# A change to a kernel

A Trainium2 kernel in raw Bass. Each change is traced through the code before it is run; then its result is given, and at the end why.

## The inputs

The reference program's inputs, by name, type and shape:

~~~text
x: float32 [4, 1024, 512]
ctx_1024: float32 [4, 1024, 512]
L0_xattn_Wq: float32 [512, 512]
L0_xattn_Wk: float32 [512, 512]
L0_xattn_Wv: float32 [512, 512]
L0_xattn_bv: float32 [512]
L0_xattn_Wo: float32 [512, 512]
L0_xattn_bo: float32 [512]
L0_ffn_controller: float32 [512, 32, 4]
L0_ffn_f1: float32 [512, 32, 4, 32]
L0_ffn_bias: float32 [32, 4, 32]
L0_ffn_f2: float32 [32, 4, 32, 512]
~~~

## The kernel

This version passes the check below. Parts that the changes do not touch are left out, as marked.

~~~python
from contextlib import ExitStack
import concourse.bass as bass
from concourse import mybir
F32 = mybir.dt.float32
F32R = mybir.dt.float32r
BF16 = mybir.dt.bfloat16
ALU = mybir.AluOpType
ACT = mybir.ActivationFunctionType
AX = mybir.AxisListType
P = 128
B, S, D = 4, 1024, 512
H, HD = 16, 32
HG = 4
NG = H // HG
T = B * S
CH = 512
NCH = T // CH
KD = D // P
TT = CH // P
E, ES = 32, 4
NE = E * ES
F = 32
GT = E
NGR = T // GT
E4 = NE // 4
EPS = 1e-5
SCALE = float(HD) ** -0.5
MASKED = -1e30
class Plan:
    pass
def scratch(nc):
    m = Plan()
    m.q_hi = nc.dram_tensor("q_hi", (NG, P, T), F32).ap()
    m.q_lo = nc.dram_tensor("q_lo", (NG, P, T), F32).ap()
    m.k_hi = nc.dram_tensor("k_hi", (NG, P, T), F32).ap()
    m.k_lo = nc.dram_tensor("k_lo", (NG, P, T), F32).ap()
    m.v = nc.dram_tensor("v_rows", (T, D), F32).ap()
    m.o = nc.dram_tensor("o_t", (NG, P, T), F32).ap()
    m.pick = nc.dram_tensor("pick_rows", (T // P, NE, P), F32).ap()
    m.x2 = nc.dram_tensor("x_mid", (T, D), F32).ap()
# ... lines 41 to 43 left out
def project(nc, a, m):
    with ExitStack() as ctx:
        def sb(name, shape, dt):
            return ctx.enter_context(nc.sbuf_tensor(name, shape, dt))
        def sem(name):
            return ctx.enter_context(nc.semaphore(name))
# ... lines 50 to 75 left out
        bank = ctx.enter_context(nc.psum_tensor("p1_bank", [P, 8, 512], F32))
        W_ORDER = (1, 2, 0)
# ... lines 78 to 99 left out
        GPC = 16
        APC = 12
        CHAIN = 8
        with nc.Block() as block:
            @block.sync
            def _(sp):
                sp.dma_start(x_in[:], xr[0]).then_inc(x_loaded, 16)
                sp.dma_start(ident[:], a.ident).then_inc(consts_in, 16)
                sp.dma_start(bv_row[:], a.bv.unsqueeze(0).broadcast_to([P, D])).then_inc(consts_in, 16)
                sp.dma_start(c_in[:], cr[0]).then_inc(c_loaded, 16)
                for i in W_ORDER:
                    w = (a.wq_t, a.wk_t, a.wv_t)[i]
                    sp.dma_start(w_raw[:, i], w.rearrange("(k p) n -> p k n", p=P)).then_inc(w_in[i], 16)
                def body(c, last):
                    cur, nxt = held(sp, c), held(sp, c + 1)
                    x_free, k_done = held(sp, c * TT + TT), held(sp, c * GPC + 8)
                    v_done, q_done = held(sp, c * GPC + 12), held(sp, c * GPC + 16)
                    if not last:
                        sp.wait_ge(xn_ready, x_free)
                        sp.dma_start(x_in[:], xr[nxt]).then_inc(x_loaded, 16)
                        sp.wait_ge(c_lo_done, nxt)
                        sp.dma_start(c_in[:], cr[nxt]).then_inc(c_loaded, 16)
                    sp.wait_ge(lo_done, k_done)
                    sp.dma_start(by_chunk["k_hi"][cur], k_hi[:].bitcast(F32)).then_inc(k_stored, 16)
                    sp.dma_start(by_chunk["k_lo"][cur], k_lo[:].bitcast(F32)).then_inc(k_stored, 16)
                    sp.wait_ge(lo_done, v_done)
                    sp.dma_start(vr[cur], v_out[:]).then_inc(v_stored, 16)
                    sp.wait_ge(lo_done, q_done)
                    sp.dma_start(by_chunk["q_hi"][cur], q_hi[:].bitcast(F32)).then_inc(q_stored, 16)
                    sp.dma_start(by_chunk["q_lo"][cur], q_lo[:].bitcast(F32)).then_inc(q_stored, 16)
                with sp.Fori(0, NCH - 1) as c:
                    body(c, False)
                body(NCH - 1, True)
                sp.wait_ge(k_stored, 32 * NCH)
                sp.wait_ge(v_stored, 16 * NCH)
                sp.wait_ge(q_stored, 32 * NCH)
            @block.scalar
            def _(act):
                def weight_hi(n):
                    i = W_ORDER[n]
                    act.wait_ge(w_in[i], 16)
                    act.copy(w_hi[:, i], w_raw[:, i]).then_inc(w_hi_done, 1)
                def next_chunk_sd(c):
                    act.wait_ge(chain, c * CHAIN + 3)
                    act.activation(sd[:], ve[:], ACT.Sqrt).then_inc(sd_ready, 1)
                def next_chunk_hi(c, first):
                    act.wait_ge(c_loaded, 16 * c + 16)
                    if not first:
                        act.wait_ge(filled, (c - 1) * GPC + 12)
                    act.copy(c_hi[:], c_in[:]).then_inc(c_hi_done, 1)
                next_chunk_sd(0)
                next_chunk_hi(0, True)
                weight_hi(0)
                def body(c, first, last):
                    for k in range(KD):
                        act.wait_ge(filled, c * GPC + k + 1)
                        act.copy(t_hi[:, k], bank[:, k]).then_inc(hi_done, 1)
                    if first:
                        weight_hi(1)
                        weight_hi(2)
                    for g in range(NG):
                        act.wait_ge(filled, c * GPC + 4 + g + 1)
                        if not first and g == 0:
                            act.wait_ge(k_stored, 32 * c)
                        act.copy(k_hi[:, g], bank[:, 4 + g]).then_inc(hi_done, 1)
                    if not last:
                        next_chunk_sd(c + 1)
                        next_chunk_hi(c + 1, False)
                    for g in range(NG):
                        act.wait_ge(filled, c * GPC + 12 + g + 1)
                        if not first and g == 0:
                            act.wait_ge(q_stored, 32 * c)
                        act.copy(q_hi[:, g], bank[:, 4 + g]).then_inc(hi_done, 1)
                body(0, True, False)
                with act.Fori(1, NCH - 1) as c:
                    body(c, False, False)
                body(NCH - 1, False, True)
            @block.vector
            def _(dve):
                def link(c, n, ins):
                    ins.then_inc(chain, 1)
                    dve.wait_ge(chain, c * CHAIN + n)
                def ln_rstd(c, n):
                    dve.wait_ge(sd_ready, c + 1)
                    link(c, n, dve.reciprocal(r0[:], sd[:]))
                    link(c, n + 1, dve.tensor_tensor(r1[:], r0[:], r0[:], ALU.mult))
                    link(c, n + 2, dve.tensor_tensor(r2[:], r1[:], ve[:], ALU.mult))
                    link(c, n + 3, dve.tensor_scalar(r1[:], r2[:], -0.5, 1.5, ALU.mult, ALU.add))
                    link(c, n + 4, dve.tensor_tensor(rstd[:], r0[:], r1[:], ALU.mult))
                def ln_apply(c, t, first):
                    if not first and t == 0:
                        dve.wait_ge(filled, (c - 1) * GPC + 4)
                    dve.tensor_scalar(xn[:, t], x_in[:, t], mv[:, t, 0:1], rstd[:, t:t + 1],
                                      ALU.subtract, ALU.mult).then_inc(xn_ready, 1)
                def ctx_lo(c, first):
                    dve.wait_ge(c_hi_done, c + 1)
                    dve.tensor_tensor(c_lo[:], c_in[:], c_hi[:].bitcast(F32), ALU.subtract).then_inc(c_lo_done, 1)
                def stats_all(c):
                    dve.wait_ge(x_loaded, 16 * c + 16)
                    for t in range(TT):
                        ins = dve.bn_stats(stats[:, t], x_in[:, t])
                    link(c, 1, ins)
                    dve.memset(gate[:], 0.0)
                    for t in range(TT):
                        ins = dve.bn_aggr(mv[:, t], stats[:, t])
                    link(c, 2, ins)
                    link(c, 3, dve.tensor_scalar(ve[:], mv[:, :, 1], EPS, None, ALU.add))
                stats_all(0)
                ln_rstd(0, 4)
                for t in range(TT):
                    ln_apply(0, t, True)
                ctx_lo(0, True)
                def weight_lo(n):
                    i = W_ORDER[n]
                    dve.wait_ge(w_hi_done, n + 1)
                    dve.tensor_tensor(w_lo[:, i], w_raw[:, i], w_hi[:, i].bitcast(F32),
                                      ALU.subtract).then_inc(w_lo_done, 1)
                weight_lo(0)
                def body(c, first, last):
                    for k in range(KD):
                        dve.wait_ge(hi_done, c * APC + k + 1)
                        dve.tensor_tensor(t_lo[:, k], bank[:, k], t_hi[:, k].bitcast(F32),
                                          ALU.subtract).then_inc(lo_done, 1)
                    if first:
                        dve.wait_ge(consts_in, 32)
                        weight_lo(1)
                        weight_lo(2)
                    for g in range(NG):
                        dve.wait_ge(hi_done, c * APC + 4 + g + 1)
                        dve.tensor_tensor(k_lo[:, g], bank[:, 4 + g], k_hi[:, g].bitcast(F32),
                                          ALU.subtract).then_inc(lo_done, 1)
                    if not last:
                        stats_all(c + 1)
                    for t in range(TT):
                        dve.wait_ge(filled, c * GPC + 8 + t + 1)
                        if not first and t == 0:
                            dve.wait_ge(v_stored, 16 * c)
                        dve.tensor_tensor(v_out[:, t], bank[:, t], bv_row[:], ALU.add).then_inc(lo_done, 1)
                        if not last and t == 0:
                            ln_rstd(c + 1, 4)
                        if not last:
                            ln_apply(c + 1, t, False)
                    if not last:
                        ctx_lo(c + 1, False)
                    for g in range(NG):
                        dve.wait_ge(hi_done, c * APC + 8 + g + 1)
                        dve.tensor_tensor(q_lo[:, g], bank[:, 4 + g], q_hi[:, g].bitcast(F32),
                                          ALU.subtract).then_inc(lo_done, 1)
                body(0, True, False)
                with dve.Fori(1, NCH - 1) as c:
                    body(c, False, False)
                body(NCH - 1, False, True)
            @block.tensor
            def _(pe):
                pe.wait_ge(consts_in, 32)
                def split_product(out, lhs, rhs):
                    for k in range(KD):
                        (lh, ll), (rh, rl) = lhs(k), rhs(k)
                        pe.matmul(out, lh, rh, start=(k == 0), stop=False)
                        pe.matmul(out, lh, rl, start=False, stop=False)
                        mm = pe.matmul(out, ll, rh, start=False, stop=(k == KD - 1))
                    mm.then_inc(filled, 1)
                def body(c, first):
                    pe.wait_ge(xn_ready, c * TT + TT)
                    for k in range(KD):
                        if not first:
                            pe.wait_ge(lo_done, (c - 1) * GPC + 8 + k + 1)
                        for t in range(TT):
                            mm = pe.transpose(bank[:, k, t * P:(t + 1) * P], xn[:, t, k * P:(k + 1) * P], ident[:])
                        mm.then_inc(filled, 1)
                    pe.wait_ge(c_lo_done, c + 1)
                    if first:
                        pe.wait_ge(w_lo_done, 1)
                    for g in range(NG):
                        if not first:
                            pe.wait_ge(lo_done, (c - 1) * GPC + 12 + g + 1)
                        split_product(bank[:, 4 + g],
                                      lambda k: [w[:, 1, k, g * P:(g + 1) * P] for w in (w_hi, w_lo)],
                                      lambda k: [c_hi[:, k], c_lo[:, k]])
                    if first:
                        pe.wait_ge(w_lo_done, 2)
                    for t in range(TT):
                        pe.wait_ge(lo_done, c * GPC + t + 1)
                        split_product(bank[:, t],
                                      lambda k: [x[:, k, t * P:(t + 1) * P] for x in (c_hi, c_lo)],
                                      lambda k: [w_hi[:, 2, k], w_lo[:, 2, k]])
                    if first:
                        pe.wait_ge(w_lo_done, 3)
                    for g in range(NG):
                        pe.wait_ge(lo_done, c * GPC + 4 + g + 1)
                        split_product(bank[:, 4 + g],
                                      lambda k: [w[:, 0, k, g * P:(g + 1) * P] for w in (w_hi, w_lo)],
                                      lambda k: [t_hi[:, k], t_lo[:, k]])
                body(0, True)
                with pe.Fori(1, NCH) as c:
                    body(c, False)
def attend(nc, a, m):
    NIT = B * NG
    ST = S // P
    SLOTS = 3
    R = 3 * HD
    STEPS = [(0, 0), (0, 3), (0, 1), (0, 2)] + [(1, j) for j in (4, 0, 5, 1, 6, 2, 7, 3)]
    NS = len(STEPS)
    WIDTH = [CH * (sh + 1) - max(CH * sh, P * j) for sh, j in STEPS]
    DIAG = [k for k, (sh, j) in enumerate(STEPS) if P * j >= CH * sh]
    CHUNKS = []
    for h in range(HG):
        for i in range(ST):
            if i >= 4:
                CHUNKS.append((h, i, 0, CH, False))
            t0 = CH * (i // 4)
            CHUNKS.append((h, i, t0, (i + 1) * P - t0, True))
    NC = len(CHUNKS)
    MAX_STEPS = 9
    LOADS = 7 * 16
    DUE = [NC * sum(WIDTH[:k]) // sum(WIDTH[:MAX_STEPS]) for k in range(MAX_STEPS + 1)]
    RP = 8
    RW = CH // RP
    AFTER = {6 + 3 * q: q for q in range(RP)}
    with ExitStack() as ctx:
        def sb(name, shape, dt):
            return ctx.enter_context(nc.sbuf_tensor(name, shape, dt))
        def sem(name):
            return ctx.enter_context(nc.semaphore(name))
        ks = [sb(f"k_stack{i}", [P, HG, S], F32R) for i in range(SLOTS)]
        qs = [sb(f"q_stack{i}", [P, HG, S], F32R) for i in range(SLOTS)]
        vt = [sb(f"v_tile{i}", [P, ST, P], F32) for i in range(SLOTS)]
        pt = sb("p_t", [P, 2, HG, CH], F32)
        mask_f = sb("mask_f", [P, 2, P], F32)
        mask_st = sb("mask_st", [P, 2, P], BF16)
        ident = sb("ident2", [P, P], F32)
        ident_b = sb("ident_b", [P, P], BF16)
        ones = sb("ones", [P, HD], F32)
        mx_a = sb("mx_a", [P, HG * ST], F32)
        mx_b = sb("mx_b", [P, HG * ST], F32)
        mx = sb("mx", [P, HG * ST], F32)
        m_row = sb("m_row", [HG * ST, P], F32R)
        o_sb = sb("o_sb", [P, 2, CH], F32)
        d_sb = sb("d_sb", [P, 2, CH], F32)
        r_sb = sb("r_sb", [P, 2, CH], F32)
        o_n = sb("o_n", [P, 2, CH], F32)
        bank = ctx.enter_context(nc.psum_tensor("p2_bank", [P, 8, 512], F32))
        MX, OB, DB = 4, 6, 7
        const_in = sem("const_in")
        const_ready = sem("const_ready")
        loaded = [sem(f"loaded{i}") for i in range(SLOTS)]
        scored = sem("scored")
        exp_done = sem("exp_done")
        masked = sem("masked")
        step_done = sem("step_done")
        mx_filled = sem("mx_filled")
        mx_read = sem("mx_read")
        mx_ready = sem("mx_ready")
        mx_turned = sem("mx_turned")
        m_row_ready = sem("m_row_ready")
        m_placed = sem("m_placed")
        o_read = sem("o_read")
        inverted = sem("inverted")
        divided = sem("divided")
        o_stored = [sem(f"o_stored{i}") for i in range(2)]
        def load(eng, it, slot):
            b, g = it // NG, it % NG
            for stack, parts in ((ks[slot], (m.k_hi, m.k_lo, m.k_hi)), (qs[slot], (m.q_hi, m.q_hi, m.q_lo))):
                for r, part in enumerate(parts):
                    src = part.rearrange("g (h p) (b s) -> b g p h s", p=HD, b=B)[b, g]
                    eng.dma_start(stack[r * HD:(r + 1) * HD].bitcast(F32), src).then_inc(loaded[slot], 16)
            src = m.v.rearrange("(b t p) (g n) -> b g p t n", b=B, p=P, g=NG)[b, g]
            eng.dma_start(vt[slot][:], src).then_inc(loaded[slot], 16)
        with nc.Block() as block:
            @block.sync
            def _(sp):
                sp.dma_start(mask_f[:], a.mask_st.rearrange("v s t -> s v t")).then_inc(const_in, 16)
                sp.dma_start(ident[:], a.ident).then_inc(const_in, 16)
                load(sp, 0, 0)
                load(sp, 1, 1)
                def place_max(it, slot):
                    sp.wait_ge(m_row_ready, it)
                    sp.dma_start(qs[slot][R:R + 1].rearrange("p h s -> p (h s)").bitcast(F32),
                                 m_row[:].bitcast(F32)).then_inc(m_placed, 16)
                def store(it, half, n):
                    sp.wait_ge(divided, n)
                    sp.dma_start(m.o.rearrange("g p (b s) -> b g p s", b=B)[it // NG, it % NG][:, half * CH:(half + 1) * CH],
                                 o_n[:, half]).then_inc(o_stored[half], 16)
                def body(it, slot, first, last, more):
                    prev = held(sp, it - 1)
                    ahead = held(sp, it + 2)
                    steps, two_it = held(sp, it * NS), held(sp, it * 2)
                    this_half, place_at = held(sp, it * 2 - 1), held(sp, it + 2)
                    if more:
                        if not first:
                            sp.wait_ge(step_done, steps)
                        load(sp, ahead, (slot + 2) % SLOTS)
                    if not first:
                        store(prev, 0, this_half)
                        store(prev, 1, two_it)
                    if not last:
                        place_max(place_at, (slot + 1) % SLOTS)
                place_max(1, 0)
                body(0, 0, True, False, True)
                with sp.Fori(0, (NIT - 4) // SLOTS) as g:
                    for u in range(SLOTS):
                        body(g * SLOTS + (1 + u), (1 + u) % SLOTS, False, False, True)
                for it in range(NIT - 3, NIT):
                    body(it, it % SLOTS, False, it == NIT - 1, it + 2 < NIT)
                store(NIT - 1, 0, 2 * NIT - 1)
                store(NIT - 1, 1, 2 * NIT)
                for half in range(2):
                    sp.wait_ge(o_stored[half], 16 * NIT)
            @block.gpsimd
            def _(pool):
                pool.wait_ge(const_in, 32)
                pool.tensor_copy(ident_b[:], ident[:]).then_inc(const_ready, 1)
                pool.tensor_copy(mask_st[:], mask_f[:]).then_inc(const_ready, 1)
                def mask(it, k):
                    first_tile = STEPS[k][1] == 0
                    e0 = ident[:, 0:1]
                    for h in range(HG):
                        pool.wait_ge(exp_done, (it * NS + k) * HG + h + 1)
                        pool.tensor_tensor(pt[:, k % 2, h, 0:1], e0, e0, ALU.mult if first_tile else ALU.subtract)
                        part = pt[:, k % 2, h, 1:P]
                        pool.affine_select(part, part, [[1, P - 1]], ALU.is_ge, 0.0, base=0,
                                           channel_multiplier=-1).then_inc(masked, 1)
                def divide(it, half, first):
                    pool.wait_ge(inverted, (it * 2 + half) * RP + RP)
                    if not first:
                        pool.wait_ge(o_stored[half], it * 16)
                    pool.tensor_tensor(o_n[:, half], o_sb[:, half], r_sb[:, half], ALU.mult).then_inc(divided, 1)
                def body(it, first, second):
                    for k in DIAG:
                        mask(it, k)
                        if k == 0 and not first:
                            divide(it - 1, 0, second)
                        if k == 8 and not first:
                            divide(it - 1, 1, second)
                body(0, True, False)
                body(1, False, True)
                with pool.Fori(2, NIT) as it:
                    body(it, False, False)
                divide(NIT - 1, 0, False)
                divide(NIT - 1, 1, False)
            @block.vector
            def _(dve):
                dve.memset(ones[:], 1.0).then_inc(const_ready, 1)
                dve.memset(mx_b[:], -3e38).then_inc(const_ready, 1)
                for i in range(SLOTS):
                    dve.memset(ks[i][R:R + 1].bitcast(F32), 1.0).then_inc(const_ready, 1)
                dve.wait_ge(const_ready, 7)
                def invert(hf, half, q, first):
                    if q == 0:
                        dve.wait_ge(o_read, hf * 2 + 2)
                        if not first:
                            dve.wait_ge(divided, hf - 1)
                    dve.reciprocal(r_sb[:, half, q * RW:(q + 1) * RW], d_sb[:, half, q * RW:(q + 1) * RW]
                                   ).then_inc(inverted, 1)
                def maxima(it, first, older, older_first):
                    for n, (h, i, t0, w, diag) in enumerate(CHUNKS):
                        if n == 0 and not first:
                            dve.wait_ge(mx_ready, it)
                        dve.wait_ge(mx_filled, it * NC + n + 1)
                        to = mx_a if t0 == 0 else mx_b
                        dve.tensor_reduce(to[:, h * ST + i:h * ST + i + 1], bank[:, MX + n % 2, 0:w], AX.X,
                                          ALU.max).then_inc(mx_read, 1)
                        if n in AFTER and older:
                            invert(it * 2 - 3, 1, AFTER[n], older_first)
                    dve.wait_ge(mx_read, it * NC + NC)
                    if not first:
                        dve.wait_ge(mx_turned, it)
                    dve.tensor_tensor(mx[:], mx_a[:], mx_b[:], ALU.max).then_inc(mx_ready, 1)
                    if not first:
                        for q in range(RP):
                            invert(it * 2 - 2, 0, q, not older)
                maxima(0, True, False, False)
                maxima(1, False, False, False)
                maxima(2, False, True, True)
                with dve.Fori(3, NIT) as it:
                    maxima(it, False, True, False)
                for hf in range(2 * NIT - 3, 2 * NIT):
                    for q in range(RP):
                        invert(hf, hf % 2, q, False)
            @block.scalar
            def _(act):
                def negate(it, first):
                    act.wait_ge(mx_turned, it + 1)
                    if not first:
                        act.wait_ge(m_placed, it * 16)
                    act.activation(m_row[:], bank[0:HG * ST, MX, 0:P], ACT.Copy, scale=-1.0).then_inc(m_row_ready, 1)
                def take(it, half, first):
                    act.wait_ge(step_done, it * NS + (4 if half == 0 else NS))
                    if not first:
                        act.wait_ge(divided, it * 2 + half - 1)
                    act.copy(o_sb[:, half], bank[:, OB]).then_inc(o_read, 1)
                    act.copy(d_sb[:, half], bank[:, DB]).then_inc(o_read, 1)
                def body(it, first, last):
                    for k, (sh, j) in enumerate(STEPS):
                        w = CH * (sh + 1) - max(CH * sh, P * j)
                        for h in range(HG):
                            act.wait_ge(scored, (it * NS + k) * HG + h + 1)
                            if h == 0 and not (first and k < 2):
                                act.wait_ge(step_done, it * NS + k - 1)
                            act.activation(pt[:, k % 2, h, 0:w], bank[:, h, 0:w], ACT.Exp,
                                           scale=SCALE).then_inc(exp_done, 1)
                        if k == 0 and not first:
                            take(it - 1, 1, False) if not isinstance(it, int) or it > 1 else take(0, 1, True)
                        if k == 4:
                            take(it, 0, first)
                        if k == MAX_STEPS and not last:
                            negate(it + 1, False)
                negate(0, True)
                body(0, True, False)
                body(1, False, False)
                with act.Fori(2, NIT - 1) as it:
                    body(it, False, False)
                body(NIT - 1, False, True)
                take(NIT - 1, 1, False)
            @block.tensor
            def _(pe):
                pe.wait_ge(const_ready, 7)
                def chunk(it, n, slot, first):
                    h, i, t0, w, diag = CHUNKS[n]
                    if n == 0 and not first:
                        pe.wait_ge(m_row_ready, it)
                    if not (first and n < 2):
                        pe.wait_ge(mx_read, it * NC + n - 1)
                    out = bank[:, MX + n % 2, 0:w]
                    mm = pe.matmul(out, qs[slot][0:R, h, i * P:(i + 1) * P], ks[slot][0:R, h, t0:t0 + w],
                                   start=True, stop=not diag)
                    if diag:
                        mm = pe.matmul(bank[:, MX + n % 2, w - P:w], ident_b[:], mask_st[:, 1 if i == 0 else 0],
                                       start=False, stop=True)
                    mm.then_inc(mx_filled, 1)
                def turn(it):
                    pe.wait_ge(mx_ready, it + 1)
                    pe.transpose(bank[0:HG * ST, MX, 0:P], mx[:], ident[:]).then_inc(mx_turned, 1)
                def scores(it, k, slot, first, heads):
                    sh, j = STEPS[k]
                    s0 = max(CH * sh, P * j)
                    w = CH * (sh + 1) - s0
                    if k == 0 and heads[0] == 0:
                        pe.wait_ge(m_placed, it * 16 + 16)
                    for h in heads:
                        if not (first and k == 0):
                            pe.wait_ge(exp_done, (it * NS + k - 1) * HG + h + 1)
                        pe.matmul(bank[:, h, 0:w], ks[slot][0:R + 1, h, j * P:(j + 1) * P],
                                  qs[slot][0:R + 1, h, s0:s0 + w], start=True, stop=True).then_inc(scored, 1)
                def values(it, k, slot, first):
                    sh, j = STEPS[k]
                    s0 = max(CH * sh, P * j)
                    w = CH * (sh + 1) - s0
                    c0 = s0 - CH * sh
                    if k in (0, 4) and not (first and k == 0):
                        pe.wait_ge(o_read, (it * 2 + sh) * 2)
                    for h in range(HG):
                        if k in DIAG:
                            pe.wait_ge(masked, (it * len(DIAG) + DIAG.index(k)) * HG + h + 1)
                        else:
                            pe.wait_ge(exp_done, (it * NS + k) * HG + h + 1)
                        pe.matmul(bank[h * HD:(h + 1) * HD, OB, c0:c0 + w], vt[slot][:, j, h * HD:(h + 1) * HD],
                                  pt[:, k % 2, h, 0:w], start=(k in (0, 4)), stop=(k in (3, NS - 1)),
                                  tile_position=(0, h * HD), skip_group_check=True)
                def sums(k):
                    sh, j = STEPS[k]
                    c0 = max(0, P * j - CH * sh)
                    w = CH - c0
                    for h in range(HG):
                        mm = pe.matmul(bank[h * HD:(h + 1) * HD, DB, c0:c0 + w], ones[:],
                                       pt[:, k % 2, h, 0:w], start=(k in (0, 4)), stop=(k in (3, NS - 1)),
                                       tile_position=(0, h * HD), skip_group_check=True)
                    mm.then_inc(step_done, 1)
                def body(it, slot, first, last, load_count):
                    nslot = (slot + 1) % SLOTS
                    for k in range(NS):
                        due = []
                        if not last:
                            if k == 0:
                                pe.wait_ge(loaded[nslot], load_count)
                            if k < MAX_STEPS:
                                due = list(range(DUE[k], DUE[k + 1]))
                        def some(parts_left):
                            for _ in range(-(-len(due) // parts_left)):
                                chunk(it + 1, due.pop(0), nslot, False)
                        nxt = (it, k + 1, slot) if k < NS - 1 else None if last else (it + 1, 0, nslot)
                        if nxt:
                            scores(*nxt, False, (0, 1))
                        some(4)
                        if nxt:
                            scores(*nxt, False, (2, 3))
                        if k == MAX_STEPS and not last:
                            turn(it + 1)
                        some(3)
                        values(it, k, slot, first)
                        some(2)
                        sums(k)
                        some(1)
                pe.wait_ge(loaded[0], LOADS)
                for n in range(NC):
                    chunk(0, n, 0, True)
                turn(0)
                scores(0, 0, 0, True, range(HG))
                body(0, 0, True, False, LOADS)
                with pe.Fori(0, (NIT - 4) // SLOTS) as g:
                    for u in range(SLOTS):
                        body(g * SLOTS + (1 + u), (1 + u) % SLOTS, False, False,
                             (g + (2 + u) // SLOTS + 1) * LOADS)
                for it in range(NIT - 3, NIT):
                    body(it, it % SLOTS, False, it == NIT - 1, ((it + 1) // SLOTS + 1) * LOADS)
def dispatch(nc, a, m, inner):
    NT = S // P
    GB = S // GT
    GQ = P // GT
    CHAIN = 7
    with ExitStack() as ctx:
        def sb(name, shape, dt):
            return ctx.enter_context(nc.sbuf_tensor(name, shape, dt))
        def sem(name):
            return ctx.enter_context(nc.semaphore(name))
        f1 = sb("f1_sb", [P, KD, NE * F], F32)
        disp = sb("disp_t", [P, KD, NE, GB], F32)
        wo_raw = disp[:, 0, 0:NE // 2].rearrange("p e g -> p (e g)").rearrange("p (k n) -> p k n", k=KD)
        wo_hi = sb("wo_hi", [P, KD, D], F32R)
        wo_lo = sb("wo_lo", [P, KD, D], F32R)
        ctl = sb("ctl", [P, KD, NE], F32)
        bo_row = sb("bo_row", [P, D], F32)
        bias = sb("bias_sb", [P, E4], F32)
        ident = sb("ident3", [P, P], F32)
        tie = sb("tie", [P, GT], F32)
        blocks = sb("blocks3", [P, GQ], F32)
        o_raw = sb("o_raw", [P, 2, KD, P], F32)
        o_hi = sb("o_hi", [P, 2, KD, P], F32R)
        o_lo = sb("o_lo", [P, 2, KD, P], F32R)
        xb = sb("xb", [P, 2, D], F32)
        x2 = sb("x2", [P, 2, D], F32)
        xn = sb("xn3", [P, D], F32)
        xn_hi = sb("xn_hi", [P, 2, D], F32R)
        xn_lo = sb("xn_lo", [P, 2, D], F32R)
        xn_t = sb("xn_t", [P, 2, KD, P], F32)
        stats = sb("stats3", [P, 6], F32)
        mv = sb("mv3", [P, 2], F32)
        ve = sb("ve3", [P, 1], F32)
        sd = sb("sd3", [P, 1], F32)
        r0 = sb("r03", [P, 1], F32)
        r1 = sb("r13", [P, 1], F32)
        rstd = sb("rstd3", [P, 1], F32)
        gate = sb("gate3", [P, 1], F32)
        logits = sb("logits", [P, P], F32)
        best = sb("best", [P, GQ], F32)
        pick_t = sb("pick_t", [P, 2, P], F32)
        pick = sb("pick", [P, 2, GQ, NE], F32R)
        bank = ctx.enter_context(nc.psum_tensor("p3_bank", [P, 8, 512], F32))
        A, TB, LB, DB, EB, FB = 0, 2, 3, 4, 5, (7, 4)
        const_in = sem("c3_in")
        f1_in = sem("f1_in")
        wo_split = sem("wo_split")
        o_loaded = [sem(f"o_loaded{i}") for i in range(2)]
        x_loaded = [sem(f"x3_loaded{i}") for i in range(2)]
        x2_stored = [sem(f"x2_stored{i}") for i in range(2)]
        pick_stored = [sem(f"pick_stored{i}") for i in range(2)]
        o_hi_done = sem("o_hi_done")
        o_lo_done = sem("o_lo_done")
        xb_done = sem("xb_done")
        attended = sem("attended")
        x2_done = sem("x2_done")
        chain = sem("chain3")
        sd_done = sem("sd3_done")
        xn_done = sem("xn3_done")
        xn_hi_done = sem("xn3_hi_done")
        xn_lo_done = sem("xn3_lo_done")
        turned = sem("turned")
        xn_t_done = sem("xn_t_done")
        routed = sem("routed")
        tie_done = sem("tie_done")
        best_done = sem("best_done")
        pick_t_done = sem("pick_t_done")
        pick_turned = sem("pick_turned")
        pick_done = sem("pick_done")
        gathered = sem("gathered")
        taken_a = sem("taken_a")
        taken_v = sem("taken_v")
        hidden = sem("hidden")
        biased = sem("biased")
        relued = sem("relued")
        o_src = m.o.rearrange("g p (i s) -> i p g s", s=P)
        x_src = a.x.rearrange("b s d -> (b s) d").rearrange("(i p) d -> i p d", p=P)
        x2_dst = m.x2.rearrange("(i p) d -> i p d", p=P)
        with nc.Block() as block:
            @block.sync
            def _(sp):
                for dst, src in ((wo_raw, a.wo_t.rearrange("(k p) n -> p k n", p=P)),
                                 (ident[:], a.ident), (ctl[:], a.controller.rearrange("(k p) n -> p k n", p=P)),
                                 (bo_row[:], a.bo.unsqueeze(0).broadcast_to([P, D])),
                                 (tie[:], a.tie_row.unsqueeze(0).broadcast_to([P, GT])),
                                 (blocks[:], a.block_cols), (bias[:], a.bias_col)):
                    sp.dma_start(dst, src).then_inc(const_in, 16)
                def load(i, n, first):
                    tile, free = held(sp, i), held(sp, i - 1)
                    if not (first and n < 2):
                        sp.wait_ge(o_lo_done, free)
                    sp.dma_start(o_raw[:, n % 2], o_src[tile]).then_inc(o_loaded[n % 2], 16)
                    if not (first and n < 2):
                        sp.wait_ge(x2_done, free)
                    sp.dma_start(xb[:, n % 2], x_src[tile]).then_inc(x_loaded[n % 2], 16)
                load(0, 0, True)
                load(1, 1, True)
                sp.dma_start(f1[:], a.f1.rearrange("(k p) n -> p k n", p=P)).then_inc(f1_in, 16)
                for n in range(2, NT):
                    load(n, n, True)
                with sp.Fori(1, B) as b:
                    for n in range(NT):
                        load(b * NT + n, n, False)
            def stages(b, n):
                known = isinstance(b, int)
                return (not (known and b == B), not (known and b == 0 and n < 1) and not (known and b == B and n > 0),
                        not (known and b == 0 and n < 2))
            @block.gpsimd
            def _(pool):
                pool.wait_ge(const_in, 16 * 7)
                def o_part(b, n):
                    pool.wait_ge(o_hi_done, b * NT + n + 1)
                    pool.tensor_tensor(o_lo[:, n % 2], o_raw[:, n % 2], o_hi[:, n % 2].bitcast(F32),
                                       ALU.subtract).then_inc(o_lo_done, 1)
                def x_part(b, n):
                    pool.wait_ge(x_loaded[n % 2], (b * (NT // 2) + n // 2) * 16 + 16)
                    pool.tensor_tensor(xb[:, n % 2], xb[:, n % 2], bo_row[:], ALU.add).then_inc(xb_done, 1)
                def body(b, first, last):
                    for n in range(NT):
                        i = b * NT + n
                        if n < NT - 1 or not last:
                            o_part(b + (n + 1) // NT, (n + 1) % NT)
                            x_part(b + (n + 1) // NT, (n + 1) % NT)
                        pool.wait_ge(xn_hi_done, i + 1)
                        if not (first and n < 2):
                            pool.wait_ge(gathered, (i - 1) * KD)
                        pool.tensor_tensor(xn_lo[:, n % 2], xn[:], xn_hi[:, n % 2].bitcast(F32),
                                           ALU.subtract).then_inc(xn_lo_done, 1)
                o_part(0, 0)
                x_part(0, 0)
                body(0, True, False)
                with pool.Fori(1, B - 1) as b:
                    body(b, False, False)
                body(B - 1, False, True)
            @block.scalar
            def _(act):
                act.wait_ge(const_in, 16 * 7)
                act.copy(wo_hi[:], wo_raw).then_inc(wo_split, 1)
                def o_part(b, n, first):
                    act.wait_ge(o_loaded[n % 2], (b * (NT // 2) + n // 2) * 16 + 16)
                    if not (first and n < 2):
                        act.wait_ge(attended, b * NT + n - 1)
                    act.copy(o_hi[:, n % 2], o_raw[:, n % 2]).then_inc(o_hi_done, 1)
                def take(b, n, k):
                    act.wait_ge(gathered, (b * NT + n - 2) * KD + k + 1)
                    if n == 2 and k == 0 and not (isinstance(b, int) and b == 0):
                        act.wait_ge(hidden, b * 2)
                    to = (n - 2) % NT
                    act.copy(disp[:, k, :, to * GQ:(to + 1) * GQ].rearrange("p e g -> p g e"),
                             bank[:, EB + k % 2].rearrange("p (g e) -> p g e", g=GQ)).then_inc(taken_a, 1)
                def slot(b, n, first, last):
                    i = b * NT + n
                    head, middle, tail = stages(b, n)
                    if head and not (last and n == NT - 1):
                        o_part(b + (n + 1) // NT, (n + 1) % NT, first and n < 1)
                    if middle:
                        act.wait_ge(turned, i)
                        if not (first and n < 3):
                            act.wait_ge(routed, i - 2)
                        act.copy(xn_t[:, (n - 1) % 2], bank[:, TB]).then_inc(xn_t_done, 1)
                    if tail:
                        take(b, n, 0)
                    if head:
                        act.wait_ge(chain, i * CHAIN + 3)
                        act.activation(sd[:], ve[:], ACT.Sqrt).then_inc(sd_done, 1)
                    if tail:
                        take(b, n, 2)
                        take(b, n, 3)
                        act.dma_start(m.pick[i - 2], pick_t[:, n % 2]).then_inc(pick_stored[n % 2], 16)
                    if head:
                        act.dma_start(x2_dst[i], x2[:, n % 2]).then_inc(x2_stored[n % 2], 16)
                        act.wait_ge(xn_done, i + 1)
                        if not (first and n < 2):
                            act.wait_ge(gathered, (i - 1) * KD)
                        act.copy(xn_hi[:, n % 2], xn[:]).then_inc(xn_hi_done, 1)
                o_part(0, 0, True)
                for n in range(NT):
                    slot(0, n, True, False)
                with act.Fori(1, B - 1) as b:
                    for n in range(NT):
                        slot(b, n, False, False)
                for n in range(NT):
                    slot(B - 1, n, False, True)
                for n in range(2):
                    slot(B, n, False, True)
                for u in range(2):
                    act.wait_ge(x2_stored[u], 16 * B * NT // 2)
                    act.wait_ge(pick_stored[u], 16 * B * NT // 2)
# ... lines 793 to 880 left out
            def _(pe):
                pe.wait_ge(wo_split, 2)
                def project_out(n, ks):
                    for k in ks:
                        oh, ol = o_hi[:, n % 2, k], o_lo[:, n % 2, k]
                        pe.matmul(bank[:, A + n % 2], oh, wo_hi[:, k], start=(k == 0), stop=False)
                        pe.matmul(bank[:, A + n % 2], oh, wo_lo[:, k], start=False, stop=False)
                        mm = pe.matmul(bank[:, A + n % 2], ol, wo_hi[:, k], start=False, stop=(k == KD - 1))
                    return mm
                def gather(i, n, first, ks):
                    for k in ks:
                        oldest = first and n == 2
                        if k == 0 and not oldest:
# ... lines 894 to 966 left out
def expand(nc, a, m, inner):
    GB = S // GT
    NT = S // P
    GQ = P // GT
    RING = 4
    STAGE = 8
    AHEAD = 3
    COMBINE = 5
    NDMA = 16
    with ExitStack() as ctx:
        def sb(name, shape, dt):
            return ctx.enter_context(nc.sbuf_tensor(name, shape, dt))
        def sem(name):
            return ctx.enter_context(nc.semaphore(name))
# ... lines 981 to 991 left out
        bank = ctx.enter_context(nc.psum_tensor("p4_bank", [P, 8, 512], F32))
# ... lines 993 to 1014 left out
        JL = E4 // NDMA
        with nc.Block() as block:
            @block.sync
            def _(sp):
                sp.dma_start(blocks[:], a.block_cols).then_inc(c_in, 16)
                def load(i):
                    sp.dma_start(f2[:, i * JL:(i + 1) * JL], a.f2[:, i * JL:(i + 1) * JL]).then_inc(f2_in[i], 16)
                for i in range(4):
                    load(i)
                def results(b):
                    for n in range(0, NT, 2):
                        cur, done = held(sp, b - 1), held(sp, (b - 1) * NT + n + 2)
                        sp.wait_ge(added, done)
                        sp.dma_start(o_dst[cur][:, n:n + 2], x2[:, n:n + 2]).then_inc(stored, 16)
                def move(b, first):
                    base, cur = held(sp, b * (E4 // 2)), held(sp, b)
                    all_stored = held(sp, b * (NT // 2) * 16)
                    for j in range(E4):
                        sp.wait_ge((staged_a, staged_v)[j % 2], base + j // 2 + 1)
                        sp.dma_start(y[j::E4], stage[:, j % STAGE]).then_inc(moved[j % STAGE], 16)
                        if first and j % JL == 1 and j // JL + 4 < NDMA:
                            load(j // JL + 4)
                        if j == E4 // 2 - 2:
                            sp.dma_start(pick[:], p_src[cur]).then_inc(pick_in, 16)
                            if not first:
                                sp.wait_ge(stored, all_stored)
                        if j >= E4 // 2 and j % 2 == 0:
                            n = (j - E4 // 2) // 2
                            sp.dma_start(x2[:, n], x2_src[cur][:, n]).then_inc(x_in, 16)
                move(0, True)
                with sp.Fori(1, B) as b:
                    results(b)
                    move(b, False)
                results(B)
                sp.wait_ge(stored, B * (NT // 2) * 16)
            @block.gpsimd
            def _(pool):
                pool.wait_ge(c_in, 16)
                def prepare(b, j, first):
                    if j % 2 == 0:
                        if j == 0:
                            pool.wait_ge(in_lo_done, b + 1)
                        if not (first and j < 4):
                            pool.wait_ge(made, b * E4 + j - 2)
                        src = values[:, b, j:j + 2].unsqueeze(2).broadcast_to([P, 2, 4, GB])
                        pool.tensor_tensor(d_lo[:, j // 2 % 2], src,
                                           blocks[:].unsqueeze(1).unsqueeze(3).broadcast_to([P, 2, 4, GB]),
                                           ALU.mult).then_inc(d_lo_done, 1)
                    else:
                        pool.wait_ge(w_hi_done, b * E4 + j + 1)
                        pool.tensor_tensor(w_lo[:, j % RING], f2[:, j], w_hi[:, j % RING].bitcast(F32),
                                           ALU.subtract).then_inc(w_lo_p, 1)
                for j in range(E4):
                    prepare(0, j, True)
                with pool.Fori(1, B) as b:
                    for j in range(E4):
                        prepare(b, j, False)
            @block.scalar
            def _(act):
                def prepare(b, j, first):
                    if j == 0:
                        if not first:
                            act.wait_ge(d_hi_done, b * (E4 // 2))
                            act.wait_ge(in_lo_done, b)
                        act.copy(in_hi[:], values[:, b]).then_inc(in_hi_done, 1)
                    if first and j % JL == 0:
                        act.wait_ge(f2_in[j // JL], 16)
                    if not (first and j < RING):
                        act.wait_ge(made, b * E4 + j - RING + 1)
                        if j % 2 == 0:
                            act.wait_ge(w_lo_v, b * (E4 // 2) + j // 2 - 1)
                        else:
                            act.wait_ge(w_lo_p, b * (E4 // 2) + j // 2 - 1)
                    act.copy(w_hi[:, j % RING], f2[:, j]).then_inc(w_hi_done, 1)
                def body(b, first, last):
                    for j in range(E4):
                        nj = j + AHEAD
                        if nj < E4:
                            prepare(b, nj, first)
                        elif not last:
                            prepare(b + 1, nj - E4, False)
                        if j % 2 == 0:
                            act.wait_ge(made, b * E4 + j + 1)
                            if not (first and j < STAGE):
                                act.wait_ge(moved[j % STAGE], (b * (E4 // STAGE) + j // STAGE) * 16)
                            act.copy(stage[:, j % STAGE], bank[:, j % RING]).then_inc(staged_a, 1)
                for j in range(AHEAD):
                    prepare(0, j, True)
                body(0, True, False)
                with act.Fori(1, B - 1) as b:
                    body(b, False, False)
                body(B - 1, False, True)
            @block.vector
            def _(dve):
                dve.wait_ge(c_in, 16)
                def prepare(b, j, first):
                    if j % 2 == 0:
                        if j == 0:
                            dve.wait_ge(in_hi_done, b + 1)
                            dve.tensor_tensor(values[:, b], values[:, b], in_hi[:].bitcast(F32),
                                              ALU.subtract).then_inc(in_lo_done, 1)
                        if not (first and j < 4):
                            dve.wait_ge(made, b * E4 + j - 2)
                        src = in_hi[:, j:j + 2].bitcast(F32).unsqueeze(2).broadcast_to([P, 2, 4, GB])
                        dve.tensor_tensor(d_hi[:, j // 2 % 2], src,
                                          blocks[:].unsqueeze(1).unsqueeze(3).broadcast_to([P, 2, 4, GB]),
                                          ALU.mult).then_inc(d_hi_done, 1)
                        dve.wait_ge(w_hi_done, b * E4 + j + 1)
                        dve.tensor_tensor(w_lo[:, j % RING], f2[:, j], w_hi[:, j % RING].bitcast(F32),
                                          ALU.subtract).then_inc(w_lo_v, 1)
                def add(b):
                    dve.wait_ge(x_in, b * NT * 16)
                    for n in range(NT):
                        dve.wait_ge(summed, (b - 1) * NT + n + 1)
                        dve.tensor_tensor(x2[:, n], bank[:, RING + n % RING], x2[:, n], ALU.add).then_inc(added, 1)
                def body(b, first, last):
                    for j in range(E4):
                        nj = j + AHEAD
                        if nj < E4:
                            prepare(b, nj, first)
                        elif not last:
                            prepare(b + 1, nj - E4, False)
                        if j % 2 == 1:
                            dve.wait_ge(made, b * E4 + j + 1)
                            if not (first and j < STAGE):
                                dve.wait_ge(moved[j % STAGE], (b * (E4 // STAGE) + j // STAGE) * 16)
                            dve.tensor_copy(stage[:, j % STAGE], bank[:, j % RING]).then_inc(staged_v, 1)
                        if j == COMBINE and not first:
                            add(b)
                for j in range(AHEAD):
                    prepare(0, j, True)
                body(0, True, False)
                with dve.Fori(1, B - 1) as b:
                    body(b, False, False)
                body(B - 1, False, True)
                add(B)
            @block.tensor
            def _(pe):
                def make(b, j, first):
                    if j % 2 == 0:
                        pe.wait_ge(d_hi_done, b * (E4 // 2) + j // 2 + 1)
                        pe.wait_ge(d_lo_done, b * (E4 // 2) + j // 2 + 1)
                        pe.wait_ge(w_lo_v, b * (E4 // 2) + j // 2 + 1)
                    else:
                        pe.wait_ge(w_lo_p, b * (E4 // 2) + j // 2 + 1)
                    if not (first and j < RING):
                        pe.wait_ge((staged_a, staged_v)[j % 2], b * (E4 // 2) + j // 2 - 1)
                    to, r = bank[:, j % RING], j % RING
                    dh, dl = (d[:, j // 2 % 2, j % 2].rearrange("p q g -> p (q g)") for d in (d_hi, d_lo))
                    pe.matmul(to, dh, w_hi[:, r], start=True, stop=False)
                    pe.matmul(to, dh, w_lo[:, r], start=False, stop=False)
                    pe.matmul(to, dl, w_hi[:, r], start=False, stop=True).then_inc(made, 1)
                def combine(b, oldest):
                    pe.wait_ge(pick_in, b * 16)
                    for u in range(STAGE):
                        pe.wait_ge(moved[u], b * (E4 // STAGE) * 16)
                    for n in range(NT):
                        if not (oldest and n < RING):
                            pe.wait_ge(added, (b - 1) * NT + n - RING + 1)
                        for g in range(GQ):
                            mm = pe.matmul(bank[g * GT:(g + 1) * GT, RING + n % RING],
                                           pick[:, n, g * GT:(g + 1) * GT], y[:, n * GQ + g],
                                           start=True, stop=True, tile_position=(0, g * GT))
                        mm.then_inc(summed, 1)
                def body(b, first):
                    for j in range(E4):
                        make(b, j, first)
                        if j == COMBINE and not first:
                            combine(b, isinstance(b, int) and b == 1)
                body(0, True)
                body(1, False)
                with pe.Fori(2, B) as b:
                    body(b, False)
                combine(B, False)
def build(nc, a, m, phases=(1, 2, 3, 4)):
# ... lines 1190 to 1193 left out
    with nc.sbuf_tensor("inner", [P, E4, NGR], F32) as inner:
# ... lines 1195 to 1226 left out
def kernel(**inputs):
# ... lines 1228 to 1232 left out
    for name, x in layout(**inputs).items():
        arrays["in_" + name] = x
        a.__dict__[name] = nc.dram_tensor("in_" + name, x.shape, mybir.dt.from_np(x.dtype), kind="ExternalInput").ap()
    a.out = nc.dram_tensor("out", (B, S, D), F32, kind="ExternalOutput").ap()
# ... lines 1237 to 1240 left out
~~~

## The check

Each version is built for the chip and then run in the instruction-level simulator with its race detector on. The run must end, and the outputs must be finite and agree with the reference within bounds. A version can fail by a data race, a semaphore race, a deadlock, NaN or inf, wrong values, a read of memory that it has not written, or a refusal by the build. The simulator fills memory that was never written with NaN and refuses most reads of bytes that still belong to an earlier tile.

## Change 1, to the kernel above

~~~diff
--- before.py
+++ after.py
@@ -342,6 +342,7 @@
         MX, OB, DB = 4, 6, 7
         const_in = sem("const_in")
         const_ready = sem("const_ready")
+        row_ready = sem("row_ready")
         loaded = [sem(f"loaded{i}") for i in range(SLOTS)]
         scored = sem("scored")
         exp_done = sem("exp_done")
@@ -410,6 +411,9 @@
                 pool.wait_ge(const_in, 32)
                 pool.tensor_copy(ident_b[:], ident[:]).then_inc(const_ready, 1)
                 pool.tensor_copy(mask_st[:], mask_f[:]).then_inc(const_ready, 1)
+                pool.wait_ge(const_ready, 4)
+                for i in range(SLOTS):
+                    pool.memset(ks[i][R:R + 1].bitcast(F32), 1.0).then_inc(row_ready, 1)
                 def mask(it, k):
                     first_tile = STEPS[k][1] == 0
                     e0 = ident[:, 0:1]
@@ -441,9 +445,7 @@
             def _(dve):
                 dve.memset(ones[:], 1.0).then_inc(const_ready, 1)
                 dve.memset(mx_b[:], -3e38).then_inc(const_ready, 1)
-                for i in range(SLOTS):
-                    dve.memset(ks[i][R:R + 1].bitcast(F32), 1.0).then_inc(const_ready, 1)
-                dve.wait_ge(const_ready, 7)
+                dve.wait_ge(const_ready, 4)
                 def invert(hf, half, q, first):
                     if q == 0:
                         dve.wait_ge(o_read, hf * 2 + 2)
@@ -513,7 +515,7 @@
                 take(NIT - 1, 1, False)
             @block.tensor
             def _(pe):
-                pe.wait_ge(const_ready, 7)
+                pe.wait_ge(const_ready, 4)
                 def chunk(it, n, slot, first):
                     h, i, t0, w, diag = CHUNKS[n]
                     if n == 0 and not first:
@@ -594,6 +596,7 @@
                 for n in range(NC):
                     chunk(0, n, 0, True)
                 turn(0)
+                pe.wait_ge(row_ready, SLOTS)
                 scores(0, 0, 0, True, range(HG))
                 body(0, 0, True, False, LOADS)
                 with pe.Fori(0, (NIT - 4) // SLOTS) as g:
~~~

### Trace

1. The diff, hunk by hunk.
   - (a) A new semaphore `row_ready` in `attend`.
   - (b) On gpsimd, after the two `tensor_copy` lines: `pool.wait_ge(const_ready, 4)`, then three memsets of `ks[i][R:R + 1].bitcast(F32)` to 1.0, each adding 1 to `row_ready`.
   - (c) On vector, the three `ks` memsets go and the wait on `const_ready` falls from 7 to 4.
   - (d) On tensor, the first wait falls from 7 to 4.
   - (e) On tensor, `pe.wait_ge(row_ready, SLOTS)` comes between `turn(0)` and `scores(0, 0, 0, True, range(HG))`.

2. The count of `const_ready`. The increments left are `ident_b` (+1) and `mask_st` (+1) on gpsimd, and `ones` (+1) and `mx_b` (+1) on vector, so the total is 4. The three waits in the block (gpsimd, vector, tensor) all ask for 4. Can a different set of increments meet 4? All four are needed, since no fifth exists, so each wait stands for all four writes. No printed line still asks for 7; sync and scalar have no wait on this semaphore.

3. Could the three waits block each other? Gpsimd passes `pool.wait_ge(const_in, 32)` once the two DMAs of sync land (16 + 16), and these depend on nothing. Its two copies are issued before its own wait for 4. Both vector memsets precede the vector wait. So 4 is always reached, and the memsets follow with no further wait, carrying `row_ready` to 3. Tensor reaches `row_ready >= 3` after 12-head-wise chunk work and `turn(0)`. Does that work need gpsimd beyond the constants? The chunks need `loaded[0]` at 112 and `mx_read` from vector; `turn(0)` needs `mx_ready` from vector. Neither hangs on `masked`. Gpsimd first stalls in `mask(0, 0)` on `exp_done`, which comes after the memsets in its program. No cycle. (Correction to the wording above: the chunk count is NC, 4 × (4 + 8) = 48.)

4. Who reads row R = 96 of `ks`? `chunk` takes `ks[slot][0:R, ...]`, rows 0 to 95, so the chunks that run ahead of the new wait never touch row 96. `scores` takes `ks[slot][0:R + 1, ...]`, rows 0 to 96. The first call is `scores(0, 0, 0, ...)` on slot 0, directly behind the new wait. In `body(0, 0, ...)` the step k = 11 issues `scores(1, 0, 1, ...)` on slot 1, and the loop goes on to slot 2. All of them come later in the tensor queue than a wait for 3, that is for all three slots. The last trip, it = 15 on slot 0, reads the same row 96, never rewritten.

5. Does a load overwrite row 96? `load` writes `stack[r * HD:(r + 1) * HD]` for r = 0, 1, 2: rows 0-31, 32-63, 64-95. `place_max` writes row 96 of `qs`, not of `ks`. So the memsets of gpsimd share no byte with the DMAs in flight into slots 0 and 1, and order between them is not needed.

6. Which orders did the old vector wait give, and do they remain? `maxima` writes columns of `mx_b` after the memset of it: the wait for 4 includes that memset's completion. Tensor reads `ident_b` and `mask_st` in diagonal chunks and `ones` in `sums`; all are among the four. `ident` in `turn` is loaded under `const_in`, which gpsimd awaited before the copies whose increments tensor awaits. Vector no longer writes `ks`, so it needs nothing from there.

7. Is the new operand legal? A gpsimd memset in SBUF, one partition starting at 96, HG × S × 4 = 16384 bytes, fp32 view of F32R. The Trainium skill's GPSIMD page lists `memset` among that engine's common operations and bars only PSUM; `ks` is in SBUF. The start partition, size and view are as in the removed lines, and 1.0 is exact in any rounded format.

8. Neighbours on gpsimd. Consecutive Pool instructions are not a barrier between Q7 cores, as the Trainium skill's GPSIMD page warns. The following `mask` writes `pt` and reads `ident`; the preceding copies write `ident_b` and `mask_st`. None reads row 96 of `ks`, and each memset has a different tensor, with its own increment. The semaphore costs one: `attend` prints 22 before the change, below the 256 on the core, of which some are reserved.

9. How `build` separates the phases is partly left out; the memset follows `const_in` and a wait, later than the vector one did, inside the same block.

10. Weighing: the riskiest access is tensor's read of `ks` row 96 in `scores`, now written by another engine under another semaphore. `pe.wait_ge(row_ready, SLOTS)` closes it, needing all three increments. No fault was found, so a pass is forecast.

Verdict before the run: it passes the check (chance of passing: 95 in 100).

### Result

The version passed the check.

## Why change 1 passed

A near version failed with a data race:

~~~text
RaceCondition: Serialization hazard (Pool instruction with Q7 core 6 writing SBUF partitions 96-111 then Pool instruction with Q7 core 0 writing SBUF partitions 96-111): the earlier instruction is Pool instruction #6 and engine Pool is only synchronized with Pool instructions through #4 when the current instruction issues; two Q7 cores both reading, or both writing, the same 16 SBUF partitions at the same time can corrupt data and hang the Pool engine (seen on trn2 hardware). Make the Pool engine wait for the earlier instruction's completion before it issues the current one.
Earlier instruction:
[cut]
~~~

From that version to this one:

~~~diff
--- before.py
+++ after.py
@@ -412,4 +412,5 @@
                 pool.tensor_copy(ident_b[:], ident[:]).then_inc(const_ready, 1)
                 pool.tensor_copy(mask_st[:], mask_f[:]).then_inc(const_ready, 1)
+                pool.wait_ge(const_ready, 4)
                 for i in range(SLOTS):
                     pool.memset(ks[i][R:R + 1].bitcast(F32), 1.0).then_inc(row_ready, 1)
~~~

The easiest place to break was the gpsimd queue: `pool.tensor_copy(ident_b[:], ident[:])` and `pool.tensor_copy(mask_st[:], mask_f[:])` cover 128 partitions, then the memsets of `ks[i][R:R + 1]` start at partition 96. Q7 cores are counted from the operand's start, so core 6 writes partitions 96-111 in a copy while core 0 serves partition 96 in a memset. The tensors differ, yet the 16 partitions are the same.

The near version lacked `pool.wait_ge(const_ready, 4)`, and its message names core 6, then core 0, writing 96-111. The earlier instruction is likely one of the copies; the printed message does not show which. The message gives the rule, and the GPSIMD page agrees that Pool program order is no barrier between cores.

With the wait, 4 needs both copies' increments, so both have completed. The three memsets share core 0. The next Pool writes, in `mask(0, 0)`, return partition 96 to core 6, but follow a wait on `exp_done`; that needs `scored`, whose first matmul follows `pe.wait_ge(row_ready, SLOTS)`, hence all three memsets. That same wait orders the row's data for `scores`.

On a chip. No chip run of this version is shown, and a pass in the simulator leaves that open.

The trace in hindsight. The forecast was right, but the real risk was never named. Step 8 looked at the right neighbours and closed them on "each memset has a different tensor": true, but the hazard goes by partitions and cores, not by tensor. Step 2 held the needed fact, that 4 requires all four increments, without applying it to the Pool copies. Step 8 is also false in "`attend` prints 22 before the change": the count is 20 (15 single names, `loaded` 3, `o_stored` 2), 21 after. Step 3's "12-head-wise" was corrected there to 48 chunks. Step 9 touches left-out lines of `build`. The result settles the doubt over the operand's legality and over the phase boundary, in the simulator.

To carry over. When work moves onto gpsimd with an operand starting at another partition than its neighbours, map each instruction's Q7 cores from its start partition and look for a completion wait on both sides, even where the tensors differ.
